# A change to a kernel

A Trainium2 kernel in Tile for eight cores. Each change is traced through the code before it is run; then its result is given, and at the end why.

## The inputs

From the reference program:

~~~python
kernel_name = 'mk_cond_seq_d1_seqx_r4_b30a02'
~~~

The reference program's inputs, by name, type and shape, before any split over the cores:

~~~text
x: bfloat16 [2, 1024, 256]
cond_1024: bfloat16 [2, 256]
L0_cond_norm1_w: bfloat16 [256]
L0_cond_film1_w: bfloat16 [256, 512]
L0_cond_film1_b: bfloat16 [512]
L0_cond_q_w: bfloat16 [256, 256]
L0_cond_q_b: bfloat16 [256]
L0_cond_k_w: bfloat16 [256, 256]
L0_cond_k_b: bfloat16 [256]
L0_cond_v_w: bfloat16 [256, 256]
L0_cond_v_b: bfloat16 [256]
L0_cond_proj_w: bfloat16 [256, 256]
L0_cond_proj_b: bfloat16 [256]
L0_cond_norm2_w: bfloat16 [256]
L0_cond_film2_w: bfloat16 [256, 512]
L0_cond_film2_b: bfloat16 [512]
L0_cond_mlp_w1: bfloat16 [256, 1024]
L0_cond_mlp_b1: bfloat16 [1024]
L0_cond_mlp_w2: bfloat16 [1024, 256]
L0_cond_mlp_b2: bfloat16 [256]
~~~

## The kernel

This version passes the check below.

~~~python
from concourse import bass, mybir
from concourse.libnrt import (
    PhysicalAddress,
    get_dma_mask_from_physical,
    logical_to_physical_core_id,
)
from concourse.masks import make_identity
F32 = mybir.dt.float32
BF16 = mybir.dt.bfloat16
ACT = mybir.ActivationFunctionType
ALU = mybir.AluOpType
AX = mybir.AxisListType
ENG = mybir.EngineType
PRE = "L0_cond_"
def input_shard_spec():
    return {"x": ("core_a", None, None), "cond_1024": ("core_a", None)}
def kernel(tc, ins, outs):
    nc = tc.nc
    out = outs[0]
    x = ins["x"]
    w = {k[len(PRE):]: v for k, v in ins.items() if k.startswith(PRE)}
    cond = ins["cond_1024"]
    with (
        tc.sbuf_pool(name="const", bufs=1) as cp,
        tc.sbuf_pool(name="junk", bufs=6) as jp,
        tc.psum_pool(name="pss", bufs=3) as pss,
        tc.psum_pool(name="psu", bufs=2) as psu,
        tc.psum_pool(name="psm", bufs=3) as psm,
        tc.manual_schedule(),
    ):
        every = cp.tile([128, 2, 7, 256], BF16, name="every")
        groups = [list(range(8))]
        condr = cp.tile([2, 128], BF16, name="condr")
        vecA = cp.tile([6, 128], BF16, name="vecA")
        qbr = cp.tile([2, 128], BF16, name="qbr")
        vecB = cp.tile([8, 128], BF16, name="vecB")
        b1r = cp.tile([128, 2, 128], BF16, name="b1r")
        brow = cp.tile([1, 2, 256], BF16, name="brow")
        xr = cp.tile([128, 8, 256], BF16, name="xr")
        own = xr
        wt = {}
        for name, cols in (("q_w", 256), ("k_w", 256), ("v_w", 256), ("proj_w", 256),
                           ("film1_w", 512), ("film2_w", 512), ("mlp_w1", 1024)):
            wt[name] = cp.tile([128, 2, cols], BF16, name=name)
        w2 = cp.tile([128, 8, 256], BF16, name="w2")
        def rows(ap, n):
            return ap[:].rearrange("(r c) -> r c", r=n)
        def wload(eng, name):
            eng.dma_start(out=wt[name][:], in_=w[name][:, :].rearrange("(k p) c -> p k c", p=128))
        wload(nc.scalar, "q_w")
        wload(nc.scalar, "k_w")
        nc.scalar.dma_start(out=condr[:], in_=cond[0, :].rearrange("(r c) -> r c", r=2))
        wload(nc.scalar, "film1_w")
        nc.scalar.preload_act_table_set("natural_log_exp_and_others")
        pid = nc.sync.partition_id()
        for c in range(4):
            nc.sync.dma_start(
                out=xr[:, 2 * c:2 * c + 2, :],
                in_=x[0, bass.ds(((pid + c) % 4) * 256, 256), :].rearrange("(p t) d -> p t d", t=2),
            )
        wload(nc.sync, "v_w")
        wload(nc.sync, "proj_w")
        wload(nc.sync, "film2_w")
        wload(nc.sync, "mlp_w1")
        nc.sync.dma_start(out=w2[:], in_=w["mlp_w2"][:, :].rearrange("(k p) c -> p k c", p=128))
        wz = cp.tile([128, 512], BF16, name="wz")
        nc.vector.memset(wz[:], 0.0)
        ident = cp.tile([128, 128], BF16, name="ident")
        make_identity(nc, ident[:])
        ones = cp.tile([1, 128], BF16, name="ones")
        nc.vector.memset(ones[:], 1.0)
        onec = cp.tile([128, 1], BF16, name="onec")
        nc.vector.memset(onec[:], 1.0)
        epsb = cp.tile([128, 1], F32, name="epsb")
        nc.vector.memset(epsb[:], 1e-6)
        ind = cp.tile([128, 4, 128], BF16, name="ind")
        nc.vector.memset(ind[:], 0.0)
        nc.vector.memset(b1r[:], 0.0)
        nc.gpsimd.dma_start(out=vecA[2:6, :], in_=rows(w["film1_b"], 4))
        nc.gpsimd.dma_start(out=vecA[0:2, :], in_=rows(w["norm1_w"], 2))
        nc.gpsimd.dma_start(out=qbr[:], in_=rows(w["q_b"], 2))
        def filler(pool, tag):
            p = pool.tile([128, 512], F32, name="wp", tag=tag)
            def fill(n, cols=128):
                for _ in range(n):
                    nc.tensor.matmul(p[:, :cols], lhsT=wz[:, :128], rhs=wz[:, :cols], start=True, stop=True)
            return fill
        with tc.collective(replica_groups=groups, shared_outs=[every[:]], sems=6) as cc:
            nc.gpsimd.dma_start(out=vecB[0:2, :], in_=rows(w["v_b"], 2))
            nc.gpsimd.dma_start(out=vecB[2:4, :], in_=rows(w["norm2_w"], 2))
            nc.gpsimd.dma_start(out=vecB[4:8, :], in_=rows(w["film2_b"], 4))
            nc.gpsimd.dma_start(out=brow[:, 0, :], in_=w["proj_b"][:].unsqueeze(0))
            nc.gpsimd.dma_start(out=b1r[0:4], in_=w["mlp_b1"][:].rearrange("(i k p) -> k i p", i=2, k=4))
            nc.gpsimd.dma_start(out=brow[:, 1, :], in_=w["mlp_b2"][:].unsqueeze(0))
            mhalf = cp.tile([128, 1], F32, name="mhalf")
            nc.gpsimd.memset(mhalf[:], -0.5)
            def transpose(dst_ps, src):
                nc.tensor.transpose(dst_ps, src, ident[: src.shape[0], : src.shape[0]])
            def columns(src, n, name):
                p = psm.tile([128, n], BF16, name="colp", tag="m")
                transpose(p[:], src[:])
                c = cp.tile([128, n], F32, name=name)
                nc.vector.tensor_copy(c[:], p[:])
                return c
            def wT(name, engine, pool=psm, tag="m"):
                p = pool.tile([128, 2, 256], BF16, name="wtp", tag=tag)
                for k in range(2):
                    for j in range(2):
                        transpose(p[:, k, j * 128:(j + 1) * 128], wt[name][:, j, k * 128:(k + 1) * 128])
                t = cp.tile([128, 2, 256], BF16, name=name + "T")
                engine(t[:], p[:])
                return t
            def merge(l, r, p, d):
                for j in range(2):
                    nc.tensor.matmul(p, lhsT=l[:, j, d * 128:(d + 1) * 128], rhs=r[:, j, :],
                                     start=(j == 0), stop=(j == 1))
            def film_mm(fw, condc):
                fps = psm.tile([128, 4], F32, name="fps", tag="m")
                for c in range(4):
                    for k in range(2):
                        nc.tensor.matmul(fps[:, c:c + 1], lhsT=fw[:, k, c * 128:(c + 1) * 128],
                                         rhs=condc[:, k:k + 1], start=(k == 0), stop=(k == 1))
                return fps
            def film(fps, bias, nw, tag):
                ss = cp.tile([128, 4], F32, name="fss" + tag)
                nc.vector.tensor_tensor(out=ss[:], in0=fps[:], in1=bias, op=ALU.add)
                a = cp.tile([128, 2], F32, name="a" + tag)
                nc.vector.scalar_tensor_tensor(out=a[:], in0=ss[:, 0:2], scalar=1.0, in1=nw,
                                               op0=ALU.add, op1=ALU.mult)
                return a, ss[:, 2:4]
            def matvec(lhs, rhs):
                p = psm.tile([128, 2], F32, name="cps", tag="m")
                for m in range(2):
                    for k in range(2):
                        nc.tensor.matmul(p[:, m:m + 1], lhsT=lhs[:, k, m * 128:(m + 1) * 128],
                                         rhs=rhs[:, k:k + 1], start=(k == 0), stop=(k == 1))
                return p
            def sumsq_dve(dst, src, start=0.0):
                j = jp.tile([128, 256], BF16, name="jd", tag="jd")
                nc.vector.tensor_tensor_reduce(out=j[:], in0=src, in1=src, scale=1.0, scalar=start,
                                               op0=ALU.mult, op1=ALU.add, accum_out=dst)
            def sumsq_act(dst, src):
                j = jp.tile([128, 256], BF16, name="ja", tag="ja")
                nc.scalar.activation(out=j[:], in_=src, func=ACT.Square, accum_out=dst)
            def ln_ms(dst, ss):
                nc.scalar.activation(out=dst, in_=ss, func=ACT.Ln, scale=1.0 / 256, bias=epsb[:])
            def rstd_act(dst, lnv, ss):
                ln_ms(lnv, ss)
                nc.scalar.activation(out=dst, in_=lnv, func=ACT.Exp, scale=-0.5)
            xT = cp.tile([128, 2, 8, 128], BF16, name="xT")
            xn = cp.tile([128, 8, 256], BF16, name="xn")
            ssq = cp.tile([128, 8], F32, name="ssq")
            lnv = cp.tile([128, 8], F32, name="lnv")
            rr = cp.tile([128, 8], F32, name="rr")
            def scale_dve(t):
                nc.vector.tensor_scalar(xn[:, t, :], xr[:, t, :], rr[:, t:t + 1], None, op0=ALU.mult)
            def scale_act(t):
                nc.scalar.activation(out=xn[:, t, :], in_=xr[:, t, :], func=ACT.Copy, scale=rr[:, t:t + 1])
            def rstd_keys(c):
                rstd_act(rr[:, 2 * c:2 * c + 2], lnv[:, 2 * c:2 * c + 2], ssq[:, 2 * c:2 * c + 2])
            def xtrans_mm(c):
                p = psm.tile([128, 2, 2, 128], BF16, name="xtp", tag="m")
                for t in range(2):
                    for d in range(2):
                        transpose(p[:, d, t, :], xn[:, 2 * c + t, d * 128:(d + 1) * 128])
                return p
            def xtrans(c, copy):
                p = xtrans_mm(c)
                copy(xT[:, :, 2 * c:2 * c + 2, :], p[:])
            fill = filler(psu, "u")
            fill(4, 512)
            wqT = wT("q_w", nc.vector.tensor_copy)
            wkT = wT("k_w", nc.vector.tensor_copy)
            sumsq_act(ssq[:, 0:1], xr[:, 0, :])
            sumsq_dve(ssq[:, 1:2], xr[:, 1, :])
            fill(2, 256)
            cps = psm.tile([128, 2], BF16, name="condp", tag="m")
            transpose(cps[:], condr[:])
            condc = cp.tile([128, 2], BF16, name="condc")
            nc.vector.tensor_copy(condc[:], cps[:])
            rstd_keys(0)
            gp = [pss.tile([128, 256], F32, name="gps", tag="s") for d in range(2)]
            vcA = columns(vecA, 6, "vcA")
            merge(wqT, wkT, gp[0][:], 0)
            fill(1, 256)
            fps1 = film_mm(wt["film1_w"], condc)
            merge(wqT, wkT, gp[1][:], 1)
            fill(2)
            qbc_ps = psm.tile([128, 2], BF16, name="qbp", tag="m")
            transpose(qbc_ps[:], qbr[:])
            sumsq_act(ssq[:, 3:4], xr[:, 3, :])
            for t in range(2):
                scale_dve(t)
            ss1 = cp.tile([128, 4], F32, name="ss1")
            nc.vector.tensor_tensor(out=ss1[:], in0=fps1[:], in1=vcA[:, 2:6], op=ALU.add)
            s1 = ss1[:, 2:4]
            qbc = cp.tile([128, 2], F32, name="qbc")
            nc.vector.tensor_copy(qbc[:], qbc_ps[:])
            a1 = cp.tile([128, 2], F32, name="a1")
            nc.vector.scalar_tensor_tensor(out=a1[:], in0=ss1[:, 0:2], scalar=1.0, in1=vcA[:, 0:2],
                                           op0=ALU.add, op1=ALU.mult)
            s1b = cp.tile([128, 2], BF16, name="s1b")
            nc.vector.tensor_copy(s1b[:], s1)
            sumsq_act(ssq[:, 2:3], xr[:, 2, :])
            G = cp.tile([128, 2, 256], BF16, name="G")
            nc.scalar.activation(out=G[:, 0, :], in_=gp[0][:], func=ACT.Copy, scale=a1[:, 0:1])
            nc.vector.tensor_scalar(G[:, 1, :], gp[1][:], a1[:, 1:2], None, op0=ALU.mult)
            rstd_keys(1)
            fill(4)
            p_x0 = xtrans_mm(0)
            cqp = matvec(wt["q_w"], s1b)
            cq = cp.tile([128, 2], BF16, name="cq")
            nc.vector.tensor_tensor(out=cq[:], in0=cqp[:], in1=qbc[:], op=ALU.add)
            nc.vector.tensor_copy(xT[:, :, 0:2, :], p_x0[:])
            a1s = cp.tile([128, 2], F32, name="a1s")
            nc.vector.tensor_scalar(a1s[:], a1[:], 1.0 / 16, None, op0=ALU.mult)
            fill(8)
            gk = matvec(wkT, cq)
            PT = cp.tile([128, 2, 256], BF16, name="PT")
            pps = []
            for e in range(2):
                p = pss.tile([128, 256], F32, name="ptp", tag="s")
                for d in range(2):
                    nc.tensor.matmul(p[:], lhsT=G[:, d, e * 128:(e + 1) * 128], rhs=xT[:, d, 0:2, :],
                                     start=(d == 0), stop=(d == 1))
                pps.append(p)
            for t in (5, 7):
                sumsq_act(ssq[:, t:t + 1], xr[:, t, :])
            gcol = cp.tile([128, 2], F32, name="gcol")
            nc.vector.tensor_tensor(out=gcol[:], in0=gk[:], in1=a1s[:], op=ALU.mult)
            for t in (2, 3):
                scale_dve(t)
            nc.scalar.activation(out=PT[:, 0, :], in_=pps[0][:], func=ACT.Identity,
                                 scale=a1s[:, 0:1], bias=gcol[:, 0:1])
            nc.vector.tensor_scalar(PT[:, 1, :], pps[1][:], a1s[:, 1:2], gcol[:, 1:2],
                                    op0=ALU.mult, op1=ALU.add)
            sumsq_dve(ssq[:, 6:7], xr[:, 6, :])
            vcB = columns(vecB, 8, "vcB")
            xtrans(1, nc.vector.tensor_copy)
            fps2 = film_mm(wt["film2_w"], condc)
            sumsq_act(ssq[:, 4:5], xr[:, 4, :])
            nc.gpsimd.tensor_copy(ind[0:4], ident[0:4, 0:4].unsqueeze(2).to_broadcast([4, 4, 128]))
            rstd_act(rr[:, 4:8], lnv[:, 4:8], ssq[:, 4:8])
            AT = cp.tile([128, 2, 8, 128], BF16, name="AT")
            def scores(t, h):
                p = pss.tile([128, 4, 128], F32, name="sp", tag="s")
                for j in range(4):
                    for e in range(2):
                        nc.tensor.matmul(p[:, j, :], lhsT=xT[:, e, 4 * h + j, :], rhs=PT[:, e, t * 128:(t + 1) * 128],
                                         start=(j == 0 and e == 0), stop=(e == 1), skip_group_check=True)
                nc.scalar.activation(out=AT[:, t, 4 * h:4 * h + 4, :], in_=p[:], func=ACT.Exp)
            ups = [None, None]
            lps = [None, None]
            def values(t, h):
                if h == 0:
                    ups[t] = psu.tile([128, 256], F32, name="ups", tag="u")
                p = ups[t]
                for j in range(4 * h, 4 * h + 4):
                    for e in range(2):
                        nc.tensor.matmul(p[:, e * 128:(e + 1) * 128], lhsT=xn[:, j, e * 128:(e + 1) * 128], rhs=AT[:, t, j, :],
                                         start=(j == 0 and e == 0), stop=(j == 7), skip_group_check=True)
            def row_sums(t):
                lps[t] = psm.tile([128, 1], F32, name="lps", tag="m")
                for j in range(8):
                    nc.tensor.matmul(lps[t][:], lhsT=AT[:, t, j, :], rhs=onec[:], start=(j == 0), stop=(j == 7))
            scores(0, 0)
            a2, s2 = film(fps2, vcB[:, 4:8], vcB[:, 2:4], "2")
            for t in (4, 5):
                scale_dve(t)
            cvp = matvec(wt["v_w"], s1b)
            scores(1, 0)
            for t in (6, 7):
                scale_dve(t)
            xtrans(2, nc.vector.tensor_copy)
            cv = cp.tile([128, 2], F32, name="cv")
            nc.vector.tensor_tensor(out=cv[:], in0=cvp[:], in1=vcB[:, 0:2], op=ALU.add)
            cvb = cp.tile([128, 2, 128], BF16, name="cvb")
            nc.gpsimd.tensor_copy(cvb[:], cv[:].unsqueeze(2).to_broadcast([128, 2, 128]))
            p_wvT = psu.tile([128, 2, 256], BF16, name="wtp", tag="u")
            for k in range(2):
                for j in range(2):
                    transpose(p_wvT[:, k, j * 128:(j + 1) * 128], wt["v_w"][:, j, k * 128:(k + 1) * 128])
            xtrans(3, nc.vector.tensor_copy)
            wvT = cp.tile([128, 2, 256], BF16, name="v_wT")
            nc.vector.tensor_copy(wvT[:], p_wvT[:])
            a2r = cp.tile([128, 2], F32, name="a2r")
            nc.vector.tensor_scalar(a2r[:], a2[:], 16.0, None, op0=ALU.mult)
            values(0, 0)
            scores(0, 1)
            cyp = psm.tile([128, 256], F32, name="cyp", tag="m")
            for k in range(2):
                nc.tensor.matmul(cyp[:], lhsT=cvb[:, k, :], rhs=wt["proj_w"][:, k, :], start=(k == 0), stop=False)
            nc.tensor.matmul(cyp[:], lhsT=ones[:], rhs=brow[:, 0, :], start=False, stop=True)
            xres = cp.tile([128, 2, 256], F32, name="xres")
            for t in range(2):
                nc.vector.tensor_tensor(out=xres[:, t, :], in0=cyp[:], in1=own[:, t, :], op=ALU.add)
            wvpp = [psm.tile([128, 256], F32, name="wvpp", tag="m") for d in range(2)]
            merge(wvT, wt["proj_w"], wvpp[0][:], 0)
            merge(wvT, wt["proj_w"], wvpp[1][:], 1)
            wvp = cp.tile([128, 2, 256], BF16, name="wvp")
            nc.vector.tensor_scalar(wvp[:, 0, :], wvpp[0][:], a1[:, 0:1], None, op0=ALU.mult)
            scores(1, 1)
            nc.scalar.activation(out=wvp[:, 1, :], in_=wvpp[1][:], func=ACT.Copy, scale=a1[:, 1:2])
            nc.scalar.preload_act_table_set("gelu_and_others")
            values(0, 1)
            row_sums(0)
            UT = cp.tile([128, 2, 2, 128], BF16, name="UT")
            rL = cp.tile([128, 2], F32, name="rL")
            x1 = cp.tile([128, 2, 256], F32, name="x1")
            h2T = cp.tile([128, 2, 2, 128], BF16, name="h2T")
            ss2 = cp.tile([128, 2], F32, name="ss2")
            r2 = cp.tile([128, 2], F32, name="r2")
            x1b = cp.tile([128, 2, 256], BF16, name="x1b")
            diag = cp.tile([128, 2, 128], BF16, name="diag")
            g = cp.tile([128, 8, 2, 128], BF16, name="g")
            res = cp.tile([128, 2, 256], BF16, name="res")
            def collect(t):
                nc.vector.tensor_copy(UT[:, t], ups[t][:].rearrange("p (a b) -> p a b", a=2))
            def inverse(t):
                nc.vector.reciprocal(rL[:, t:t + 1], lps[t][:])
            def project(t):
                p = psm.tile([128, 256], F32, name="yp", tag="m")
                for e in range(2):
                    nc.tensor.matmul(p[:], lhsT=UT[:, t, e, :], rhs=wvp[:, e, :], start=(e == 0), stop=(e == 1))
                return p
            def add_residual(t, p):
                nc.vector.scalar_tensor_tensor(out=x1[:, t, :], in0=p[:], scalar=rL[:, t:t + 1], in1=xres[:, t, :],
                                               op0=ALU.mult, op1=ALU.add)
            def residual(t, p):
                add_residual(t, p)
                sumsq_dve(ss2[:, t:t + 1], x1[:, t, :], 256e-6)
                nc.gpsimd.tensor_tensor(out=r2[:, t:t + 1], in0=ss2[:, t:t + 1], in1=mhalf[:], op=ALU.pow)
            def norm2_copy(t):
                nc.vector.tensor_copy(x1b[:, t, :], x1[:, t, :])
            def norm2_diag(t):
                nc.vector.tensor_scalar(diag[:, t, :], ident[:], r2[:, t:t + 1], None, op0=ALU.mult)
            def norm2(t):
                ps = []
                for d in range(2):
                    p = psm.tile([128, 128], F32, name="x2p", tag="m")
                    nc.tensor.matmul(p[:], lhsT=x1b[:, t, d * 128:(d + 1) * 128], rhs=diag[:, t, :], start=True, stop=True)
                    ps.append(p)
                nc.vector.tensor_scalar(h2T[:, 0, t, :], ps[0][:], a2r[:, 0:1], s2[:, 0:1], op0=ALU.mult, op1=ALU.add)
                nc.scalar.activation(out=h2T[:, 1, t, :], in_=ps[1][:], func=ACT.Identity,
                                     scale=a2r[:, 1:2], bias=s2[:, 1:2])
            def up_bias(i, pool, tag):
                p = pool.tile([128, 4, 128], F32, name="m1p", tag=tag)
                nc.tensor.matmul(p[:], lhsT=b1r[:, i, :], rhs=ind[:], start=True, stop=False, skip_group_check=True)
                return p
            def up(t, i, p):
                for j in range(4):
                    for d in range(2):
                        c = (i * 4 + j) * 128
                        nc.tensor.matmul(p[:, j, :], lhsT=wt["mlp_w1"][:, d, c:c + 128], rhs=h2T[:, d, t, :],
                                         start=False, stop=(d == 1), skip_group_check=True)
                nc.scalar.activation(out=g[:, 4 * i:4 * i + 4, t, :], in_=p[:], func=ACT.Gelu)
            def down_bias():
                p = psu.tile([128, 256], F32, name="m2p", tag="u")
                nc.tensor.matmul(p[:], lhsT=ones[:], rhs=brow[:, 1, :], start=True, stop=False)
                return p
            def down(t, p):
                for j in range(8):
                    nc.tensor.matmul(p[:], lhsT=g[:, j, t, :], rhs=w2[:, j, :], start=False, stop=(j == 7))
                nc.vector.tensor_tensor(out=res[:, t, :], in0=p[:], in1=x1[:, t, :], op=ALU.add)
            inside = cp.tile([128, 2], F32, name="inside")
            good = cp.tile([128, 2], BF16, name="good")
            count = cp.tile([1, 1], mybir.dt.int32, name="count")
            def redo():
                nc.scalar.preload_act_table_set("natural_log_exp_and_others")
                A = cp.tile([128, 2, 8, 128], BF16, name="A")
                nmx = cp.tile([128, 2, 2], F32, name="nmx")
                nm = cp.tile([128, 2], F32, name="nm")
                L2 = cp.tile([128, 2, 2], F32, name="L2")
                L = cp.tile([128, 2], F32, name="L")
                ln2 = cp.tile([128, 2], F32, name="ln2")
                eps256 = cp.tile([128, 1], F32, name="eps256")
                nc.vector.memset(eps256[:], 256e-6)
                for t in range(2):
                    sps = []
                    for h in range(2):
                        p = psm.tile([128, 512], F32, name="rsp", tag="m")
                        for e in range(2):
                            nc.tensor.matmul(p[:], lhsT=PT[:, e, t * 128:(t + 1) * 128],
                                             rhs=xT[:, e, 4 * h:4 * h + 4, :], start=(e == 0), stop=(e == 1))
                        nc.vector.tensor_reduce(out=nmx[:, t, h:h + 1], in_=p[:], axis=AX.X, op=ALU.max, negate=True)
                        sps.append(p)
                    nc.vector.tensor_tensor(out=nm[:, t:t + 1], in0=nmx[:, t, 0:1], in1=nmx[:, t, 1:2], op=ALU.min)
                    for h in range(2):
                        nc.scalar.activation(out=A[:, t, 4 * h:4 * h + 4, :], in_=sps[h][:].rearrange("p (a b) -> p a b", a=4),
                                             func=ACT.Exp, bias=nm[:, t:t + 1], accum_out=L2[:, t, h:h + 1])
                    nc.vector.tensor_tensor(out=L[:, t:t + 1], in0=L2[:, t, 0:1], in1=L2[:, t, 1:2], op=ALU.add)
                    nc.vector.reciprocal(rL[:, t:t + 1], L[:, t:t + 1])
                    for h in range(2):
                        p = psm.tile([128, 4, 128], BF16, name="rat", tag="m")
                        for j in range(4):
                            transpose(p[:, j, :], A[:, t, 4 * h + j, :])
                        nc.vector.tensor_copy(AT[:, t, 4 * h:4 * h + 4, :], p[:])
                    p = psm.tile([128, 2, 128], F32, name="rup", tag="m")
                    for j in range(8):
                        for e in range(2):
                            nc.tensor.matmul(p[:, e, :], lhsT=xn[:, j, e * 128:(e + 1) * 128], rhs=AT[:, t, j, :],
                                             start=(j == 0 and e == 0), stop=(j == 7), skip_group_check=True)
                    nc.vector.tensor_copy(UT[:, t], p[:])
                    add_residual(t, project(t))
                    sumsq_act(ss2[:, t:t + 1], x1[:, t, :])
                    nc.scalar.activation(out=ln2[:, t:t + 1], in_=ss2[:, t:t + 1], func=ACT.Ln, bias=eps256[:])
                    nc.scalar.activation(out=r2[:, t:t + 1], in_=ln2[:, t:t + 1], func=ACT.Exp, scale=-0.5)
                    norm2_copy(t)
                norm2_diag(0)
                norm2(0)
                nc.scalar.preload_act_table_set("gelu_and_others")
                for i in range(2):
                    up(0, i, up_bias(i, psm, "m"))
            collect(0)
            inverse(0)
            values(1, 0)
            y0 = project(0)
            row_sums(1)
            values(1, 1)
            residual(0, y0)
            inverse(1)
            collect(1)
            nc.vector.tensor_scalar(inside[:], rL[:], 1e25, None, op0=ALU.is_le)
            norm2_copy(0)
            nc.vector.scalar_tensor_tensor(out=good[:], in0=rL[:], scalar=1e-25, in1=inside[:], op0=ALU.is_ge, op1=ALU.mult)
            u00 = up_bias(0, pss, "s")
            u01 = up_bias(1, pss, "s")
            d0 = down_bias()
            y1 = project(1)
            cntp = psm.tile([1, 1], F32, name="cntp", tag="m")
            for t in range(2):
                nc.tensor.matmul(cntp[:], lhsT=good[:, t:t + 1], rhs=onec[:], start=(t == 0), stop=(t == 1))
            norm2_diag(0)
            nc.vector.tensor_copy(count[:], cntp[:])
            norm2(0)
            d1 = down_bias()
            u11 = up_bias(1, pss, "s")
            residual(1, y1)
            rows_good = nc.values_load(count[:1, :1], engines=[ENG.PE, ENG.DVE, ENG.Activation], min_val=0, max_val=256)
            up(0, 0, u00)
            up(0, 1, u01)
            norm2_copy(1)
            with tc.If(rows_good < 256, preferred_fallthrough_block=False):
                redo()
            norm2_diag(1)
            norm2(1)
            u10 = up_bias(0, pss, "s")
            down(0, d0)
            up(1, 0, u10)
            up(1, 1, u11)
            down(1, d1)
            oflat = out[:, :, :].rearrange("b n d -> (b n) d").rearrange("(r p t) d -> p t r d", p=128, t=2)
            sets = ((1, 2), (3, 4, 5, 6), (7,))
            for arm in tc.SwitchCoreId([ENG.Pool, ENG.SP, ENG.Activation], n=128):
                rank = arm.logical % 8
                if rank == 0:
                    cc.wait_entry_barrier(synchronizes=[every[:]])
                    def arrive(t, k):
                        inc = 0
                        for r in sets[k]:
                            src = logical_to_physical_core_id(arm.logical + r)
                            inc += get_dma_mask_from_physical(src, arm.pa.phys).bit_count()
                        cc.wait_inc(cc.sems[3 * t + k], inc, acquire=[every[:, t, sets[k][0] - 1:sets[k][-1]]])
                    def store(eng, t, k):
                        lo, hi = sets[k][0], sets[k][-1] + 1
                        eng.dma_start(out=oflat[:, t, lo:hi], in_=every[:, t, lo - 1:hi - 1])
                    for t in range(2):
                        for k in range(3):
                            arrive(t, k)
                    nc.sync.dma_start(out=oflat[:, 0, 0], in_=res[:, 0, :])
                    store(nc.sync, 0, 0)
                    store(nc.sync, 0, 1)
                    store(nc.scalar, 0, 2)
                    nc.scalar.dma_start(out=oflat[:, 1, 0], in_=res[:, 1, :])
                    store(nc.sync, 1, 0)
                    store(nc.scalar, 1, 1)
                    store(nc.sync, 1, 2)
                else:
                    root = PhysicalAddress.from_phys(logical_to_physical_core_id(arm.logical - rank))
                    mask = get_dma_mask_from_physical(arm.pa.phys, root.phys)
                    k = [rank in ranks for ranks in sets].index(True)
                    for t in range(2):
                        cc.remote_dma(every[:, t, rank - 1], res[:, t, :], remote_sem=cc.sems[3 * t + k], pid=root.pnc,
                                      routing_id=root.rid, dma_engine_mask=mask)
~~~

## The check

Each version is built for the chip and then run in the instruction-level simulator with its race detector on. The run must end, and the outputs must be finite and agree with the reference within bounds. A version can fail by a data race, a semaphore race, a deadlock, NaN or inf, wrong values, a read of memory that it has not written, or a refusal by the build. The simulator fills memory that was never written with NaN and refuses most reads of bytes that still belong to an earlier tile. Tile gives a tile its slot at its first write; tiles of one tag take their slots in the order in which the code first writes them, while other ready work may be reordered; a deadlock over slots is found when the kernel is built. The race detector takes semaphore waits and drains, with what follows from them, as order. Queue order serves between TensorE's matmuls and transposes, except in the row-tile case below; on another engine it does not order a compute instruction's write after an earlier compute instruction's read, whatever the distance. It also counts as data races, when nothing orders them, two engines on one PSUM bank and 32-partition quadrant, reads included; two matmuls from different row tiles of one tiling mode into one bank and quadrant; and two Pool instructions in which different Q7 cores both read or both write the same 16 partitions, the cores being counted from each operand's start partition. A wait on an engine's compute instruction covers its earlier compute instructions. Most reads of SBUF or PSUM bytes last written under another tensor's name are refused, padding included.

## Change 1, to the kernel above

~~~diff
--- before.py
+++ after.py
@@ -287,23 +287,21 @@
             nc.vector.tensor_scalar(a2r[:], a2[:], 16.0, None, op0=ALU.mult)
             values(0, 0)
             scores(0, 1)
-            cyp = psm.tile([128, 256], F32, name="cyp", tag="m")
-            for k in range(2):
-                nc.tensor.matmul(cyp[:], lhsT=cvb[:, k, :], rhs=wt["proj_w"][:, k, :], start=(k == 0), stop=False)
-            nc.tensor.matmul(cyp[:], lhsT=ones[:], rhs=brow[:, 0, :], start=False, stop=True)
-            xres = cp.tile([128, 2, 256], F32, name="xres")
-            for t in range(2):
-                nc.vector.tensor_tensor(out=xres[:, t, :], in0=cyp[:], in1=own[:, t, :], op=ALU.add)
             wvpp = [psm.tile([128, 256], F32, name="wvpp", tag="m") for d in range(2)]
             merge(wvT, wt["proj_w"], wvpp[0][:], 0)
             merge(wvT, wt["proj_w"], wvpp[1][:], 1)
             wvp = cp.tile([128, 2, 256], BF16, name="wvp")
             nc.vector.tensor_scalar(wvp[:, 0, :], wvpp[0][:], a1[:, 0:1], None, op0=ALU.mult)
+            nc.scalar.activation(out=wvp[:, 1, :], in_=wvpp[1][:], func=ACT.Copy, scale=a1[:, 1:2])
+            cyp = psm.tile([128, 256], F32, name="cyp", tag="m")
+            for k in range(2):
+                nc.tensor.matmul(cyp[:], lhsT=cvb[:, k, :], rhs=wt["proj_w"][:, k, :], start=(k == 0), stop=False)
+            values(0, 1)
+            nc.tensor.matmul(cyp[:], lhsT=ones[:], rhs=brow[:, 0, :], start=False, stop=True)
+            row_sums(0)
             scores(1, 1)
-            nc.scalar.activation(out=wvp[:, 1, :], in_=wvpp[1][:], func=ACT.Copy, scale=a1[:, 1:2])
             nc.scalar.preload_act_table_set("gelu_and_others")
-            values(0, 1)
-            row_sums(0)
+            xres = cp.tile([128, 2, 256], F32, name="xres")
             UT = cp.tile([128, 2, 2, 128], BF16, name="UT")
             rL = cp.tile([128, 2], F32, name="rL")
             x1 = cp.tile([128, 2, 256], F32, name="x1")
@@ -318,13 +316,13 @@
                 nc.vector.tensor_copy(UT[:, t], ups[t][:].rearrange("p (a b) -> p a b", a=2))
             def inverse(t):
                 nc.vector.reciprocal(rL[:, t:t + 1], lps[t][:])
-            def project(t):
-                p = psm.tile([128, 256], F32, name="yp", tag="m")
+            def project(t, p):
                 for e in range(2):
-                    nc.tensor.matmul(p[:], lhsT=UT[:, t, e, :], rhs=wvp[:, e, :], start=(e == 0), stop=(e == 1))
-                return p
+                    nc.tensor.matmul(p[:, 0:256], lhsT=UT[:, t, e, :], rhs=wvp[:, e, :], start=(e == 0), stop=(e == 1))
+            def add_constant(t):
+                nc.vector.tensor_tensor(out=xres[:, t, :], in0=cyp[:], in1=own[:, t, :], op=ALU.add)
             def add_residual(t, p):
-                nc.vector.scalar_tensor_tensor(out=x1[:, t, :], in0=p[:], scalar=rL[:, t:t + 1], in1=xres[:, t, :],
+                nc.vector.scalar_tensor_tensor(out=x1[:, t, :], in0=p[:, 0:256], scalar=rL[:, t:t + 1], in1=xres[:, t, :],
                                                op0=ALU.mult, op1=ALU.add)
             def residual(t, p):
                 add_residual(t, p)
@@ -354,16 +352,13 @@
                         nc.tensor.matmul(p[:, j, :], lhsT=wt["mlp_w1"][:, d, c:c + 128], rhs=h2T[:, d, t, :],
                                          start=False, stop=(d == 1), skip_group_check=True)
                 nc.scalar.activation(out=g[:, 4 * i:4 * i + 4, t, :], in_=p[:], func=ACT.Gelu)
-            def down_bias():
-                p = psu.tile([128, 256], F32, name="m2p", tag="u")
-                nc.tensor.matmul(p[:], lhsT=ones[:], rhs=brow[:, 1, :], start=True, stop=False)
-                return p
+            def down_bias(p):
+                nc.tensor.matmul(p[:, 0:256], lhsT=ones[:], rhs=brow[:, 1, :], start=True, stop=False)
             def down(t, p):
                 for j in range(8):
-                    nc.tensor.matmul(p[:], lhsT=g[:, j, t, :], rhs=w2[:, j, :], start=False, stop=(j == 7))
-                nc.vector.tensor_tensor(out=res[:, t, :], in0=p[:], in1=x1[:, t, :], op=ALU.add)
-            inside = cp.tile([128, 2], F32, name="inside")
-            good = cp.tile([128, 2], BF16, name="good")
+                    nc.tensor.matmul(p[:, 0:256], lhsT=g[:, j, t, :], rhs=w2[:, j, :], start=False, stop=(j == 7))
+                nc.vector.tensor_tensor(out=res[:, t, :], in0=p[:, 0:256], in1=x1[:, t, :], op=ALU.add)
+            good = cp.tile([128, 2, 2], BF16, name="good")
             count = cp.tile([1, 1], mybir.dt.int32, name="count")
             def redo():
                 nc.scalar.preload_act_table_set("natural_log_exp_and_others")
@@ -372,77 +367,85 @@
                 nm = cp.tile([128, 2], F32, name="nm")
                 L2 = cp.tile([128, 2, 2], F32, name="L2")
                 L = cp.tile([128, 2], F32, name="L")
-                ln2 = cp.tile([128, 2], F32, name="ln2")
+                ln2 = cp.tile([128, 1], F32, name="ln2")
+                r2a = cp.tile([128, 1], F32, name="r2a")
                 eps256 = cp.tile([128, 1], F32, name="eps256")
                 nc.vector.memset(eps256[:], 256e-6)
+                room = (cntp, d1)
                 for t in range(2):
-                    sps = []
-                    for h in range(2):
-                        p = psm.tile([128, 512], F32, name="rsp", tag="m")
+                    for h, p in enumerate(room):
                         for e in range(2):
                             nc.tensor.matmul(p[:], lhsT=PT[:, e, t * 128:(t + 1) * 128],
                                              rhs=xT[:, e, 4 * h:4 * h + 4, :], start=(e == 0), stop=(e == 1))
                         nc.vector.tensor_reduce(out=nmx[:, t, h:h + 1], in_=p[:], axis=AX.X, op=ALU.max, negate=True)
-                        sps.append(p)
                     nc.vector.tensor_tensor(out=nm[:, t:t + 1], in0=nmx[:, t, 0:1], in1=nmx[:, t, 1:2], op=ALU.min)
-                    for h in range(2):
-                        nc.scalar.activation(out=A[:, t, 4 * h:4 * h + 4, :], in_=sps[h][:].rearrange("p (a b) -> p a b", a=4),
+                    for h, p in enumerate(room):
+                        nc.scalar.activation(out=A[:, t, 4 * h:4 * h + 4, :], in_=p[:].rearrange("p (a b) -> p a b", a=4),
                                              func=ACT.Exp, bias=nm[:, t:t + 1], accum_out=L2[:, t, h:h + 1])
                     nc.vector.tensor_tensor(out=L[:, t:t + 1], in0=L2[:, t, 0:1], in1=L2[:, t, 1:2], op=ALU.add)
                     nc.vector.reciprocal(rL[:, t:t + 1], L[:, t:t + 1])
-                    for h in range(2):
-                        p = psm.tile([128, 4, 128], BF16, name="rat", tag="m")
+                    for h, p in enumerate(room):
                         for j in range(4):
-                            transpose(p[:, j, :], A[:, t, 4 * h + j, :])
-                        nc.vector.tensor_copy(AT[:, t, 4 * h:4 * h + 4, :], p[:])
-                    p = psm.tile([128, 2, 128], F32, name="rup", tag="m")
+                            nc.tensor.matmul(p[:, j * 128:(j + 1) * 128], lhsT=A[:, t, 4 * h + j, :], rhs=ident[:],
+                                             start=(j == 0), stop=True, skip_group_check=True)
+                        nc.vector.tensor_copy(AT[:, t, 4 * h:4 * h + 4, :], p[:].rearrange("p (a b) -> p a b", a=4))
                     for j in range(8):
                         for e in range(2):
-                            nc.tensor.matmul(p[:, e, :], lhsT=xn[:, j, e * 128:(e + 1) * 128], rhs=AT[:, t, j, :],
-                                             start=(j == 0 and e == 0), stop=(j == 7), skip_group_check=True)
-                    nc.vector.tensor_copy(UT[:, t], p[:])
-                    add_residual(t, project(t))
-                    sumsq_act(ss2[:, t:t + 1], x1[:, t, :])
-                    nc.scalar.activation(out=ln2[:, t:t + 1], in_=ss2[:, t:t + 1], func=ACT.Ln, bias=eps256[:])
-                    nc.scalar.activation(out=r2[:, t:t + 1], in_=ln2[:, t:t + 1], func=ACT.Exp, scale=-0.5)
-                    norm2_copy(t)
+                            nc.tensor.matmul(cntp[:, e * 128:(e + 1) * 128], lhsT=xn[:, j, e * 128:(e + 1) * 128],
+                                             rhs=AT[:, t, j, :], start=(j == 0 and e == 0), stop=(j == 7), skip_group_check=True)
+                    nc.vector.tensor_copy(UT[:, t], cntp[:, 0:256].rearrange("p (a b) -> p a b", a=2))
+                project(0, d1)
+                project(1, y1)
+                add_residual(0, d1)
+                sumsq_act(ss2[:, 0:1], x1[:, 0, :])
+                nc.scalar.activation(out=ln2[:], in_=ss2[:, 0:1], func=ACT.Ln, bias=eps256[:])
+                nc.scalar.activation(out=r2a[:], in_=ln2[:], func=ACT.Exp, scale=-0.5)
+                nc.scalar.preload_act_table_set("gelu_and_others")
+                nc.vector.tensor_copy(r2[:, 0:1], r2a[:])
+                norm2_copy(0)
                 norm2_diag(0)
-                norm2(0)
-                nc.scalar.preload_act_table_set("gelu_and_others")
-                for i in range(2):
-                    up(0, i, up_bias(i, psm, "m"))
+                for d, p in enumerate(room):
+                    nc.tensor.matmul(p[:, 0:128], lhsT=x1b[:, 0, d * 128:(d + 1) * 128], rhs=diag[:, 0, :], start=True, stop=True)
+                    nc.vector.tensor_scalar(h2T[:, d, 0, :], p[:, 0:128], a2r[:, d:d + 1], s2[:, d:d + 1],
+                                            op0=ALU.mult, op1=ALU.add)
             collect(0)
             inverse(0)
+            add_constant(0)
+            y0 = psm.tile([128, 256], F32, name="yp", tag="m")
+            project(0, y0)
             values(1, 0)
-            y0 = project(0)
             row_sums(1)
             values(1, 1)
             residual(0, y0)
             inverse(1)
+            norm2_copy(0)
+            nc.vector.tensor_scalar(good[:, 0, :], rL[:], 1e25, None, op0=ALU.is_le)
+            nc.vector.tensor_scalar(good[:, 1, :], rL[:], 1e-25, None, op0=ALU.is_ge)
+            cntp = pss.tile([128, 512], F32, name="cntp", tag="s")
+            for i in range(4):
+                nc.tensor.matmul(cntp[0:1, 0:1], lhsT=good[:, i // 2, i % 2:i % 2 + 1], rhs=onec[:], start=(i == 0), stop=(i == 3))
+            nc.vector.tensor_copy(count[:], cntp[0:1, 0:1])
+            norm2_diag(0)
             collect(1)
-            nc.vector.tensor_scalar(inside[:], rL[:], 1e25, None, op0=ALU.is_le)
-            norm2_copy(0)
-            nc.vector.scalar_tensor_tensor(out=good[:], in0=rL[:], scalar=1e-25, in1=inside[:], op0=ALU.is_ge, op1=ALU.mult)
             u00 = up_bias(0, pss, "s")
             u01 = up_bias(1, pss, "s")
-            d0 = down_bias()
-            y1 = project(1)
-            cntp = psm.tile([1, 1], F32, name="cntp", tag="m")
-            for t in range(2):
-                nc.tensor.matmul(cntp[:], lhsT=good[:, t:t + 1], rhs=onec[:], start=(t == 0), stop=(t == 1))
-            norm2_diag(0)
-            nc.vector.tensor_copy(count[:], cntp[:])
+            d0, d1 = (psu.tile([128, 512], F32, name="m2p", tag="u") for t in range(2))
+            down_bias(d0)
+            rows_good = nc.values_load(count[:1, :1], engines=[ENG.PE, ENG.DVE, ENG.Activation], min_val=0, max_val=512,
+                                       skip_runtime_bounds_check_because="a count of ones")
             norm2(0)
-            d1 = down_bias()
-            u11 = up_bias(1, pss, "s")
-            residual(1, y1)
-            rows_good = nc.values_load(count[:1, :1], engines=[ENG.PE, ENG.DVE, ENG.Activation], min_val=0, max_val=256)
+            y1 = psm.tile([128, 256], F32, name="yp", tag="m")
+            project(1, y1)
+            add_constant(1)
+            with tc.If(rows_good < 512, preferred_fallthrough_block=False):
+                redo()
             up(0, 0, u00)
             up(0, 1, u01)
+            residual(1, y1)
             norm2_copy(1)
-            with tc.If(rows_good < 256, preferred_fallthrough_block=False):
-                redo()
             norm2_diag(1)
+            u11 = up_bias(1, pss, "s")
+            down_bias(d1)
             norm2(1)
             u10 = up_bias(0, pss, "s")
             down(0, d0)
~~~

### Trace

1. Hunks in order.
- Hunk 1: the `cyp` block moves behind `wvpp`; its bias matmul lands after `values(0, 1)`; `row_sums(0)` precedes `scores(1, 1)`; `xres` is written later. Tags "m" and "s".
- Hunk 2: `project(t, p)` takes its tile; new `add_constant(t)`.
- Hunk 3: `down_bias(p)` and `down` use `p[:, 0:256]`; `good` becomes [128, 2, 2]; `inside` goes.
- Hunk 4: `redo` allocates no PSUM and works in `cntp`, `d1`, `y1`; matmuls by `ident` replace transposes; new `r2a`.
- Hunk 4, tail: `cntp` becomes a [128, 512] tile of tag "s"; `d0, d1` are [128, 512] of tag "u"; the count limit is 512; the `If` moves before `up(0, ...)` and `residual(1, y1)`.

2. Tag "m", three slots. First writes from the changed place: wvpp0, wvpp1, cyp, lps0, y0, lps1, x2p, x2p, y1, x2p, x2p. `cyp` now lives until `add_constant(1)`, so only two slots rotate behind it. lps0 takes the slot of wvpp0 (freed by the DVE scale) and y0 that of wvpp1 (freed by the ACT Copy). lps1 takes lps0's after `inverse(0)`. The x2p pair takes y0's after `residual(0, y0)` and lps1's after `inverse(1)`; both stand earlier on DVE. y1 takes one x2p slot after its h2T read.
Can y1 wait on something behind itself? The h2T reads are in `norm2(0)`, before `project(1, y1)`, and need only `diag` and `a2r`. No cycle. `norm2(1)` then has the slots of cyp and an x2p.

3. Tag "s": sp00, sp10, sp01, sp11, cntp, u00, u01, u11, u10. cntp, u00, u01 fill all three at the `If`. u11 needs cntp released, whose last accessor is in `redo`; `u11 = up_bias(1, pss, "s")` is below the `If`. u10 needs u00, freed by the Gelu in `up(0, 0, u00)`, also earlier. It closes.

4. Tag "u": ups0, ups1, d0, d1. d0 needs `collect(0)`, which stands early. d1's first write in code is inside `redo`: `nc.tensor.matmul(p[:], lhsT=PT...` with h = 1. If the branch is skipped, the first executed write is `down_bias(d1)`. Could that write hit the slot of ups1 while `collect(1)` still reads it? PE executes `project(1, y1)` before the `If`, and it reads `UT[:, 1]`, which `collect(1)` writes. So PE has waited for that DVE read on either path. How the builder records a slot first used inside a branch is not printed; the order itself holds. `down_bias(d1)` has start=True over 256 columns and `down` reads exactly those.

5. Accumulation in `cyp`. k=0 starts, k=1 adds, then `values(0, 1)` runs in another tile, then `lhsT=ones[:]` adds with stop. The Trainium skill's PSUM page says `first_mm` clears only its own bank, and two live tiles do not share one. `values(0, 1)` has no start at all, since j begins at 4. The K=1 bias matmul sits in the same 128-column bank as the K=128 ones, but is not a second row tile of one tiling mode. Closed.

6. Reordered attention. `values(0, 1)` reads `AT[:, 0, 4:8]` from `scores(0, 1)`, still earlier. `row_sums(1)` reads all of `AT[:, 1]`; `scores(1, 1)` precedes it. The gelu preload still follows the last Exp on ACT. wvp's ACT half is written before `project(0, y0)`.

7. `xres`. `add_constant(0)` precedes `residual(0, y0)` and `add_constant(1)` precedes both the `If` and `residual(1, y1)`. It has one PSUM input, `cyp`, and one SBUF input, `own`. No unwritten read; in `redo` only `xres[:, 0]` is read.

8. Count. `good[:, 0, :]` and `good[:, 1, :]` are each [128, 2] and follow both inverses. i = 0..3 selects (0,0), (0,1), (1,0), (1,1): all four columns are written. Each good column gives 128; 4 × 128 = 512, matching `rows_good < 512` and `max_val=512`. A row outside one bound loses exactly one, so the branch is taken; a NaN compares false in both, loses two, and the branch is taken too. bf16 holds 0 and 1 exactly, and fp32 the sum. `skip_runtime_bounds_check_because` is a builder argument not shown; nothing printed contradicts it.

9. `redo`, t=0. h=0 writes cntp in full, DVE reduces; h=1 the same in d1. ACT reads both with Exp into `A`. Then four matmuls with `rhs=ident[:]` give A.T per 128 columns. Do j = 1..3 with start=False add to the old scores? j=0 has start=True, and the PSUM page says this clears the written bits of the whole bank on all four quadrants, so j = 1, 2, 3 find clear bits and overwrite. Each j has its own columns. Values are bf16 times 1, exact. The output tile is fp32, legal for a plain matmul, and the copy casts into `AT`.

10. `redo`, the values. cntp columns 0 to 255: (j=0, e=0) starts; (0, 1) finds clear bits; j=1 to 7 add. `AT` from cntp was copied before, a dependency Tile tracks, so PE waits. For t=1 the same repeats after the `UT[:, 0]` copy. Then `project(0, d1)` and `project(1, y1)` overwrite with start at e=0. y1 is [128, 256] and takes columns 0:256.

11. State left by `redo`. Token half 0: x1, r2, x1b, diag and h2T half 0 are rewritten; `up(0, ...)` now runs afterwards with u00 and u01 holding only the bias, so g is right. Half 1: y1 and `rL[:, 1]` are new, and `residual(1, y1)` comes after the `If`. d1 is reset by `down_bias(d1)`; cntp is dead. d0 is not touched in `redo`, so its bias stands.

12. Engines in the branch: PE, DVE, ACT, which are those given to `values_load`. `r2a` on ACT is copied by DVE to `r2`; no Pool instruction is inside. ACT rewriting `ss2[:, 0:1]` must follow the Pool pow's read; Tile tracks that access, and PE/DVE had already consumed r2 in `norm2_diag(0)`. Ln and Exp come before the gelu preload, and the h2T work is on DVE, so the table is right on leaving.

13. Order of DVE and Pool around the count: `norm2_diag(0)` waits for Pool, which waits for `sumsq_dve` in `residual(0, y0)`; `collect(1)` sits behind it but nothing Pool needs does. `values_load` on DVE follows its own `count` write. No cycle.

14. Names and operands. `cntp`, `d1`, `y1` are bound before `redo()` is called. The generator yields exactly two tiles. `inside` has no remaining reader; `ln2` [128, 1] is used whole. Every changed DVE instruction has one PSUM input at most. SBUF growth is a few bytes.

15. Weighing: no fault follows from the printed lines. The riskiest access is d1, first written inside the branch and again after it; `project(1, y1)` before the `If`, which must wait for `collect(1)`, orders both paths. What remains is builder treatment of that slot and of the new argument. The forecast is that the version passes.

Verdict before the run: it passes the check (chance of passing: 80 in 100).

### Result

The version passed the check.

## Why change 1 passed

A near version deadlocked:

~~~text
concourse.bass_interp.DeadlockException: Deadlock detected!
Tile rsp_543 (needed by I-544, InstMatmult from kernel.py::384) is waiting for a slot of tag 'm' of pool 'psm' (bufs=3); all of that tag's slots are held by rsp_539, yp_462, yp_524.
If the tiles on a line above must be live at the same time, raise bufs= for their tag or give some of them another tag.
Core 0, ins I-545, InstMatmult from kernel.py::384 deadlocked waiting for instruction I-544, InstMatmult from kernel.py::384 to start in instruction I-545
Core 0, ins I-546, InstTensorReduce from kernel.py::386 deadlocked waiting for instruction I-545, InstMatmult from kernel.py::384 to complete in instruction I-546
[cut]
~~~

From that version to this one (the hunks that bear on the fault; 5 others are left out):

~~~diff
--- before.py
+++ after.py
@@ -377,33 +372,30 @@
                 eps256 = cp.tile([128, 1], F32, name="eps256")
                 nc.vector.memset(eps256[:], 256e-6)
+                room = (cntp, d1)
                 for t in range(2):
-                    sps = []
-                    for h in range(2):
-                        p = psm.tile([128, 512], F32, name="rsp", tag="m")
+                    for h, p in enumerate(room):
                         for e in range(2):
                             nc.tensor.matmul(p[:], lhsT=PT[:, e, t * 128:(t + 1) * 128],
                                              rhs=xT[:, e, 4 * h:4 * h + 4, :], start=(e == 0), stop=(e == 1))
                         nc.vector.tensor_reduce(out=nmx[:, t, h:h + 1], in_=p[:], axis=AX.X, op=ALU.max, negate=True)
-                        sps.append(p)
                     nc.vector.tensor_tensor(out=nm[:, t:t + 1], in0=nmx[:, t, 0:1], in1=nmx[:, t, 1:2], op=ALU.min)
-                    for h in range(2):
-                        nc.scalar.activation(out=A[:, t, 4 * h:4 * h + 4, :], in_=sps[h][:].rearrange("p (a b) -> p a b", a=4),
+                    for h, p in enumerate(room):
+                        nc.scalar.activation(out=A[:, t, 4 * h:4 * h + 4, :], in_=p[:].rearrange("p (a b) -> p a b", a=4),
                                              func=ACT.Exp, bias=nm[:, t:t + 1], accum_out=L2[:, t, h:h + 1])
                     nc.vector.tensor_tensor(out=L[:, t:t + 1], in0=L2[:, t, 0:1], in1=L2[:, t, 1:2], op=ALU.add)
                     nc.vector.reciprocal(rL[:, t:t + 1], L[:, t:t + 1])
-                    for h in range(2):
-                        p = psm.tile([128, 4, 128], BF16, name="rat", tag="m")
+                    for h, p in enumerate(room):
                         for j in range(4):
-                            transpose(p[:, j, :], A[:, t, 4 * h + j, :])
-                        nc.vector.tensor_copy(AT[:, t, 4 * h:4 * h + 4, :], p[:])
-                    p = psm.tile([128, 2, 128], F32, name="rup", tag="m")
+                            nc.tensor.matmul(p[:, j * 128:(j + 1) * 128], lhsT=A[:, t, 4 * h + j, :], rhs=ident[:],
+                                             start=(j == 0), stop=True, skip_group_check=True)
+                        nc.vector.tensor_copy(AT[:, t, 4 * h:4 * h + 4, :], p[:].rearrange("p (a b) -> p a b", a=4))
                     for j in range(8):
                         for e in range(2):
-                            nc.tensor.matmul(p[:, e, :], lhsT=xn[:, j, e * 128:(e + 1) * 128], rhs=AT[:, t, j, :],
-                                             start=(j == 0 and e == 0), stop=(j == 7), skip_group_check=True)
-                    nc.vector.tensor_copy(UT[:, t], p[:])
-                project(0, y0)
+                            nc.tensor.matmul(cntp[:, e * 128:(e + 1) * 128], lhsT=xn[:, j, e * 128:(e + 1) * 128],
+                                             rhs=AT[:, t, j, :], start=(j == 0 and e == 0), stop=(j == 7), skip_group_check=True)
+                    nc.vector.tensor_copy(UT[:, t], cntp[:, 0:256].rearrange("p (a b) -> p a b", a=2))
+                project(0, d1)
                 project(1, y1)
-                add_residual(0, y0)
+                add_residual(0, d1)
                 sumsq_act(ss2[:, 0:1], x1[:, 0, :])
                 nc.scalar.activation(out=ln2[:], in_=ss2[:, 0:1], func=ACT.Ln, bias=eps256[:])
@@ -413,5 +405,8 @@
                 norm2_copy(0)
                 norm2_diag(0)
-                norm2(0, False)
+                for d, p in enumerate(room):
+                    nc.tensor.matmul(p[:, 0:128], lhsT=x1b[:, 0, d * 128:(d + 1) * 128], rhs=diag[:, 0, :], start=True, stop=True)
+                    nc.vector.tensor_scalar(h2T[:, d, 0, :], p[:, 0:128], a2r[:, d:d + 1], s2[:, d:d + 1],
+                                            op0=ALU.mult, op1=ALU.add)
             collect(0)
             inverse(0)
@@ -427,13 +422,14 @@
             nc.vector.tensor_scalar(good[:, 0, :], rL[:], 1e25, None, op0=ALU.is_le)
             nc.vector.tensor_scalar(good[:, 1, :], rL[:], 1e-25, None, op0=ALU.is_ge)
-            cntp = pss.tile([1, 1], F32, name="cntp", tag="s")
+            cntp = pss.tile([128, 512], F32, name="cntp", tag="s")
             for i in range(4):
-                nc.tensor.matmul(cntp[:], lhsT=good[:, i // 2, i % 2:i % 2 + 1], rhs=onec[:], start=(i == 0), stop=(i == 3))
-            nc.vector.tensor_copy(count[:], cntp[:])
+                nc.tensor.matmul(cntp[0:1, 0:1], lhsT=good[:, i // 2, i % 2:i % 2 + 1], rhs=onec[:], start=(i == 0), stop=(i == 3))
+            nc.vector.tensor_copy(count[:], cntp[0:1, 0:1])
             norm2_diag(0)
             collect(1)
             u00 = up_bias(0, pss, "s")
             u01 = up_bias(1, pss, "s")
-            d0 = down_bias()
+            d0, d1 = (psu.tile([128, 512], F32, name="m2p", tag="u") for t in range(2))
+            down_bias(d0)
             rows_good = nc.values_load(count[:1, :1], engines=[ENG.PE, ENG.DVE, ENG.Activation], min_val=0, max_val=512,
                                        skip_runtime_bounds_check_because="a count of ones")
~~~

It could most easily have broken over the three slots of tag "m" inside `redo`. Because the `If` now stands before `residual(1, y1)`, `y1` is live across the branch. `room = (cntp, d1)` keeps this right: every matmul in `redo` writes `cntp`, `d1` or `y1`, so the branch asks for no new slot of tag "m"; only `d1`, of tag "u", may take its slot there, at its first write.

The near version took `p = psm.tile([128, 512], F32, name="rsp", tag="m")` for each half and held both for the later Exp. It also wrote `project(0, y0)` and `project(1, y1)` after the loop, so both yp tiles stayed live through it. Two yp and two rsp make four tiles for `bufs=3`. The message says so: rsp_543 waits while rsp_539, yp_462 and yp_524 hold the slots. These are likely the second and first score halves, `y0` and `y1`. The rule comes from the code and the message.

In the passing version `project(0, d1)` also lets `y0` end at `residual(0, y0)`. `cntp`, `u00` and `u01` fill tag "s", with u11 and u10 first written below the branch; `d0` and `d1` fill tag "u".

The kernel before the change allocated rsp too. There both residuals stood before the `If`, so neither yp was held.

On a chip. No chip run of this version is shown, and a pass in the simulator leaves that open.

The trace in hindsight. The forecast was right. Step 1's "`redo` allocates no PSUM" with steps 3 and 4 decided it; no step counted tag "m" inside the branch, where the near version failed.

False:
- Step 1, "allocates no PSUM": `redo` calls no tile() of a PSUM pool, but `d1` is first written there and so takes its slot there, as step 4 sees. For tag "m" the step holds.
- Step 2, "need only `diag` and `a2r`": the reads in `norm2(0)` also need `x1b` through the matmuls, and `s2`. All come earlier, so its conclusion stands.
- Step 5, "the same 128-column bank": a bank holds 512 fp32 columns, and `cyp` uses 256.
- Step 12, "PE/DVE had already consumed r2 in `norm2_diag(0)`": that is one DVE instruction, and PE reads only `diag`. The order it argues for stands.
- Step 13, "nothing Pool needs does": the second pow needs the `sumsq_dve` of `residual(1, y1)`, which stands behind `norm2_diag(0)`. It holds for the first pow, and there is still no cycle.
- Step 14, "SBUF growth is a few bytes": unpadded, `inside` −8, `good` +4, `ln2` −4, `r2a` +4 give 4 bytes less per partition.

The pass settles the doubts about the builder in steps 4 and 8, the slot first used in a branch and the new argument, for the build; whether the run took the branch is not printed.

To carry over. When a consumer of a PSUM tile moves behind a conditional block, count at least the tiles live across the block plus those the block itself allocates and holds at the same time against the tag's bufs, including old tiles that the block writes again.
